# A change to a kernel

A Trainium2 kernel in Tile for eight cores. Each change is traced through the code before it is run; then its result is given, and at the end why.

## The inputs

From the reference program:

~~~python
kernel_name = 'mk_flamingo_gated_d1_seqx_r8_65349a'
~~~

The reference program's inputs, by name, type and shape, before any split over the cores:

~~~text
x: bfloat16 [32, 128, 128]
ctx_1024: bfloat16 [32, 128, 128]
mask_BxS2_ff0: bfloat16 [32, 128]
g_xattn: bfloat16 [1]
g_ffn: bfloat16 [1]
L0_xattn_wq: bfloat16 [128, 128]
L0_xattn_bq: bfloat16 [128]
L0_xattn_wk: bfloat16 [128, 128]
L0_xattn_bk: bfloat16 [128]
L0_xattn_wv: bfloat16 [128, 128]
L0_xattn_bv: bfloat16 [128]
L0_xattn_wo: bfloat16 [128, 128]
L0_xattn_bo: bfloat16 [128]
L0_ffn_gate_w: bfloat16 [128, 8]
L0_ffn_w1: bfloat16 [8, 128, 512]
L0_ffn_w3: bfloat16 [8, 128, 512]
L0_ffn_w2: bfloat16 [8, 512, 128]
~~~

## The kernel

This version passes the check below.

~~~python
from contextlib import ExitStack
import numpy as np
import ml_dtypes
import concourse.bass as bass
from concourse import mybir
from concourse.libnrt import PhysicalAddress, get_dma_mask_from_physical, logical_to_physical_core_id
AX = ("core_a", "core_b", "hbm")
BF = mybir.dt.bfloat16
F32 = mybir.dt.float32
U32 = mybir.dt.uint32
ALU = mybir.AluOpType
ACT = mybir.ActivationFunctionType
NB, S, D, H, DK, E, F = 4, 128, 128, 16, 8, 8, 512
NC = F // 128
def input_shard_spec():
    return {"x": (AX, None, None), "ctx_1024": (AX, None, None), "mask_BxS2_ff0": (AX, None)}
def send_mask(src, dst):
    full = get_dma_mask_from_physical(src, dst)
    engines = [i for i in range(16) if full >> i & 1]
    if len(engines) > 8:
        engines = engines[::2]
    return sum(1 << i for i in engines)
def constants():
    i = np.arange(128)
    window = (np.abs(i[:, None] - i[None, :]) <= 32) | (i[:, None] < 16) | (i[None, :] < 16)
    neg = np.where(window, 0.0, -1e30)
    cb = np.concatenate([np.eye(128), neg], 1).astype(ml_dtypes.bfloat16)
    hm = ((i[:, None] // 8) % 4 == np.arange(4)[None, :]).astype(np.float32)
    io = np.tile(np.arange(8, dtype=np.float32), (128, 1))
    cf = np.concatenate([np.eye(128, dtype=np.float32), hm, io], 1).astype(np.float32)
    return cb, cf
class Plan:
    def __init__(self, slots, hop=0.18):
        self.ops, self.slots, self.hop, self.log = [], slots, hop, []
    def op(self, key, eng, us, deps, fn, acq=(), rel=(), lead=0.0):
        self.ops.append((key, eng, us, tuple(deps), fn, tuple(acq), tuple(rel), lead))
    def run(self, start):
        end, free, left = dict(start), {}, list(self.ops)
        pools = {t: [0.0] * n for t, n in self.slots.items()}
        while left:
            best = None
            for i, (key, eng, us, deps, fn, acq, rel, lead) in enumerate(left):
                if any(d not in end for d in deps):
                    continue
                if any(len(pools[t]) < acq.count(t) for t in acq):
                    continue
                t0 = max([free.get(eng, 0.0)] + [end[d] + self.hop for d in deps]
                         + [sorted(pools[t])[acq.count(t) - 1] + self.hop for t in acq])
                if best is None or t0 - lead < best[0] - 1e-9:
                    best = (t0 - lead, t0, i)
            _, t0, i = best
            key, eng, us, deps, fn, acq, rel, _ = left.pop(i)
            self.log.append((t0, us, eng, key))
            for t in acq:
                pools[t].remove(min(pools[t]))
            end[key] = free[eng] = t0 + us
            for t in rel:
                pools[t].append(end[key])
            fn()
        return end
def kernel(tc, ins, outs):
    nc = tc.nc
    out = outs[0]
    ov = out.rearrange("(r b) t d -> b t r d", b=NB)
    cb_np, cf_np = constants()
    cb_d, cf_d = nc.inline_tensor(cb_np, name="const_bf"), nc.inline_tensor(cf_np, name="const_f32")
    V, A, P, T, SP = nc.vector, nc.scalar, nc.gpsimd, nc.tensor, nc.sync
    with (
        tc.sbuf_pool(name="const", bufs=1) as cst,
        tc.sbuf_pool(name="work", bufs=3) as wk,
        tc.psum_pool(name="big", bufs=5) as pbig,
        tc.psum_pool(name="misc", bufs=3) as pmisc,
    ):
        def sb(shape, dt, name):
            return cst.tile(shape, dt, name=name)
        X = [sb([128, 2, D], BF, f"X{h}") for h in range(2)]
        C = sb([128, NB, D], BF, "C")
        IDB, NEG, CF = sb([128, 128], BF, "IDB"), sb([128, 128], BF, "NEG"), sb([128, 140], F32, "CF")
        WQ, WK, WV, WO = (sb([128, 128], BF, n) for n in ("WQ", "WK", "WV", "WO"))
        GW, MK = sb([128, 8], BF, "GW"), sb([128, NB], BF, "MK")
        BQ, BK, BV = (sb([128, 1], BF, n) for n in ("BQ", "BK", "BV"))
        BO, GG = sb([1, 128], BF, "BO"), sb([128, 2], BF, "GG")
        W1, W3 = sb([128, E, F], BF, "W1"), sb([128, E, F], BF, "W3")
        W2 = sb([128, E, NC, D], BF, "W2")
        HALF, ONES, warm = sb([128, 2], F32, "HALF"), sb([1, 128], BF, "ONES"), sb([128, 2], F32, "warm")
        V.memset(HALF[:], -0.5)
        V.memset(ONES[:], 1.0)
        V.memset(warm[:], 1.0)
        P.tensor_tensor(warm[:], warm[:], HALF[:], ALU.pow)
        xv = ins["x"].rearrange("b t d -> t b d")
        SP.dma_start(out=X[0][:], in_=xv[:, 0:2])
        A.dma_start(out=C[:], in_=ins["ctx_1024"].rearrange("b t d -> t b d"))
        SP.dma_start(out=IDB[:], in_=cb_d[:, 0:128])
        SP.dma_start(out=X[1][:], in_=xv[:, 2:4])
        A.dma_start(out=WK[:], in_=ins["L0_xattn_wk"][:])
        SP.dma_start(out=BK[:], in_=ins["L0_xattn_bk"][:].unsqueeze(1))
        SP.dma_start(out=WQ[:], in_=ins["L0_xattn_wq"][:])
        SP.dma_start(out=BQ[:], in_=ins["L0_xattn_bq"][:].unsqueeze(1))
        SP.dma_start(out=CF[:], in_=cf_d[:])
        SP.dma_start(out=NEG[:], in_=cb_d[:, 128:256])
        SP.dma_start(out=WV[:], in_=ins["L0_xattn_wv"][:])
        SP.dma_start(out=MK[:], in_=ins["mask_BxS2_ff0"].rearrange("b s -> s b"))
        SP.dma_start(out=BV[:], in_=ins["L0_xattn_bv"][:].unsqueeze(1))
        SP.dma_start(out=WO[:], in_=ins["L0_xattn_wo"][:])
        SP.dma_start(out=BO[:], in_=ins["L0_xattn_bo"][:].unsqueeze(0))
        SP.dma_start(out=GG[:, 0:1], in_=ins["g_xattn"][:].unsqueeze(0).broadcast_to([128, 1]))
        SP.dma_start(out=GG[:, 1:2], in_=ins["g_ffn"][:].unsqueeze(0).broadcast_to([128, 1]))
        SP.dma_start(out=GW[:], in_=ins["L0_ffn_gate_w"][:])
        for lo, hi in ((0, 2), (2, 8)):
            SP.dma_start(out=W1[:, lo:hi], in_=ins["L0_ffn_w1"][lo:hi].rearrange("e d f -> d e f"))
            SP.dma_start(out=W3[:, lo:hi], in_=ins["L0_ffn_w3"][lo:hi].rearrange("e d f -> d e f"))
            SP.dma_start(out=W2[:, lo:hi], in_=ins["L0_ffn_w2"][lo:hi].rearrange("e (p c) d -> p e c d", c=NC))
        IDF, HM, IOT = CF[:, 0:128], CF[:, 128:132], CF[:, 132:140]
        G = [sb([128, 8, D], BF, f"G{b}") for b in range(NB)]
        A.activation(warm[:], HALF[:], ACT.Exp)
        for b in range(NB):
            V.memset(G[b][:], 0.0)
        CT, XT = sb([128, NB, 128], BF, "CT"), sb([128, NB, 128], BF, "XT")
        KT, QT = sb([128, NB, 128], BF, "KT"), sb([128, NB, 128], BF, "QT")
        QX, VX = sb([128, NB, 4, 128], BF, "QX"), sb([128, NB, H, DK + 1], BF, "VX")
        XN = sb([128, NB, D], BF, "XN")
        st, mv, rs = sb([128, NB, 6], F32, "st"), sb([128, NB, 2], F32, "mv"), sb([128, NB], F32, "rs")
        TG, EM, TGH = sb([128, 2], F32, "TG"), sb([128, NB], F32, "EM"), sb([128, 1], F32, "TGH")
        X1, BVB = sb([128, NB, D], F32, "XRES"), sb([128, 128], BF, "BVB")
        BR, WOF, GWF = sb([128, 128], F32, "BR"), sb([128, 128], F32, "WOF"), sb([128, 8], F32, "GWF")
        RD = sb([128, NB, H], F32, "RD")
        ACC, ACC2 = sb([128, NB, D], F32, "ACC"), sb([128, NB, D], F32, "ACC2")
        NT, GWT = sb([128, NB, 128], BF, "NT"), sb([128, NB, E], F32, "GWT")
        PT = [sb([128, 4, 4, 128], BF, f"PT{b}") for b in range(NB)]
        R = sb([128, NB, D], BF, "R")
        SCALE = float(1.0 / np.sqrt(DK))
        t = {}
        plan = Plan({"b": 5, "m": 3})
        op = plan.op
        def rstd(dst, var):
            P.tensor_scalar(dst, var, 1e-5, None, ALU.add)
            P.tensor_tensor(dst, dst, HALF[:, 0:dst.shape[1]], ALU.pow)
        def psum(key, pool, tag, shape, dt=F32):
            t[key] = pool.tile(shape, dt, name=key.rstrip("0123456789_"), tag=tag)
            return t[key]
        def bn(h):
            for b in (2 * h, 2 * h + 1):
                V.bn_stats(st[:, b], X[h][:, b - 2 * h])
            for b in (2 * h, 2 * h + 1):
                V.bn_aggr(mv[:, b], st[:, b])
        def xn(h):
            for b in (2 * h, 2 * h + 1):
                V.tensor_scalar(XN[:, b], X[h][:, b - 2 * h], mv[:, b, 0:1], rs[:, b:b + 1], ALU.subtract, ALU.mult)
        def xt(h):
            p = psum(f"xt{h}", pmisc, "m", [128, 2, 128], BF)
            for b in (2 * h, 2 * h + 1):
                T.transpose(p[:, b - 2 * h], XN[:, b], IDB[:])
        def qx(h):
            hb = slice(2 * h, 2 * h + 2)
            for v in range(4):
                V.tensor_scalar(QX[:, hb, v], QT[:, hb], HM[:, v:v + 1], None, ALU.mult)
        def ct():
            p = psum("ct", pmisc, "m", [128, NB, 128], BF)
            for b in range(NB):
                T.transpose(p[:, b], C[:, b], IDB[:])
        def vmm():
            p = psum("v", pbig, "b", [128, NB, 128])
            for b in range(NB):
                T.matmul(p[:, b], CT[:, b], WV[:], start=True, stop=True)
        def vx():
            for b in range(NB):
                V.tensor_scalar(VX[:, b, :, 0:DK], t["v"][:, b].rearrange("p (h k) -> p h k", h=H), EM[:, b:b + 1], None, ALU.mult)
        def brow():
            p = psum("br", pmisc, "m", [128, 128])
            T.matmul(p[:], BVB[:], WO[:], start=True, stop=False)
            T.matmul(p[:], ONES[:], BO[:], start=False, stop=True)
        op("bn0", "V", 0.62, ["x0"], lambda: bn(0), lead=0.5)
        op("rs0", "P", 0.95, ["bn0"], lambda: rstd(rs[:, 0:2], mv[:, 0:2, 1]))
        op("ct", "T", 0.43, ["c"], ct, ["m"], lead=0.3)
        op("CT", "V", 0.35, ["ct"], lambda: V.tensor_copy(CT[:], t["ct"][:]), (), ["m"], lead=0.2)
        op("k", "T", 0.45, ["CT", "wk"], lambda: T.matmul(psum("k", pbig, "b", [128, NB, 128])[:], WK[:], CT[:], start=True, stop=True), ["b"], lead=0.3)
        op("KT", "A", 0.57, ["k", "bk"], lambda: A.activation(KT[:], t["k"][:], ACT.Identity, bias=BK[:]), (), ["b"], lead=0.3)
        op("bn1", "V", 0.62, ["x1"], lambda: bn(1))
        op("xn0", "V", 0.45, ["rs0"], lambda: xn(0), lead=0.4)
        op("rs1", "P", 0.95, ["bn1"], lambda: rstd(rs[:, 2:4], mv[:, 2:4, 1]))
        for h in range(2):
            hb = slice(2 * h, 2 * h + 2)
            if h == 1:
                op("xn1", "V", 0.45, ["rs1"], lambda: xn(1), lead=0.3)
            op(f"xt{h}", "T", 0.25, [f"xn{h}"], lambda h=h: xt(h), ["m"], lead=0.4)
            op(f"XT{h}", "V", 0.2, [f"xt{h}"], lambda h=h, hb=hb: V.tensor_copy(XT[:, hb], t[f"xt{h}"][:]), (), ["m"], lead=0.4)
            op(f"q{h}", "T", 0.25, [f"XT{h}", "wq"], lambda h=h, hb=hb: T.matmul(psum(f"q{h}", pbig, "b", [128, 2, 128])[:], WQ[:], XT[:, hb], start=True, stop=True), ["b"], lead=0.4)
            op(f"QT{h}", "A", 0.36, [f"q{h}", "bq"], lambda h=h, hb=hb: A.activation(QT[:, hb], t[f"q{h}"][:], ACT.Identity, bias=BQ[:]), (), ["b"], lead=0.3)
            op(f"qx{h}", "V", 0.8, [f"QT{h}", "cf"], lambda h=h: qx(h), lead=0.4)
        def smask(b, g):
            T.matmul(psum(f"s{b}_{g}", pbig, "b", [128, 4, 128])[:], IDB[:], NEG[:].unsqueeze(1).broadcast_to([128, 4, 128]), start=True, stop=False)
        def scores(b):
            for g in range(4):
                rows = slice(32 * g, 32 * g + 32)
                T.matmul(t[f"s{b}_{g}"][:], KT[rows, b], QX[rows, b], start=False, stop=True)
        def attn_ops(b):
            for g in range(4):
                op(f"mask{b}{g}", "T", 0.43 if b == 0 else 0.3, ["neg"], lambda g=g: smask(b, g), ["b"])
            op(f"sc{b}", "T", 0.5, [f"mask{b}{g}" for g in range(4)] + [f"qx{b // 2}", "KT"], lambda: scores(b), lead=0.5)
            for g in range(4):
                op(f"exp{b}{g}", "A", 0.48, [f"sc{b}"], lambda g=g: A.activation(PT[b][:, g], t[f"s{b}_{g}"][:], ACT.Exp, scale=SCALE), (), ["b"], lead=0.2)
        def attend_ops(b):
            w = {}
            def pv():
                fp = psum(f"fp{b}", pmisc, "m", [128, 512])
                w["o"] = fp[:, 0:144].rearrange("p (h k) -> p h k", h=H)
                w["ot"], w["w"], w["n"], w["l"] = fp[:, 144:272], fp[:, 272:400], fp[:, 0:128], fp[:, 400:408]
                for h in range(H):
                    T.matmul(w["o"][:, h], PT[b][:, h // 4, h % 4], VX[:, b, h], start=True, stop=True)
            def tile(n, shape, dt=F32):
                w[n] = wk.tile(shape, dt, name=n)
                return w[n][:]
            k = f"exp{b}3"
            def seq(name, eng, us, fn, extra=(), acq=(), rel=()):
                nonlocal k
                op(f"{name}{b}", eng, us, [k, *extra], fn, acq, rel, lead=0.3 - 0.03 * b)
                k = f"{name}{b}"
            seq("pv", "T", 0.6, pv, ["VX"], ["m"])
            seq("rd", "V", 0.17, lambda: V.reciprocal(RD[:, b], w["o"][:, :, DK]))
            seq("O", "V", 0.2, lambda: V.tensor_tensor(tile("O", [128, H, DK]), w["o"][:, :, 0:DK], RD[:, b].unsqueeze(2).broadcast_to([128, H, DK]), ALU.mult))
            seq("ot", "T", 0.2, lambda: T.transpose(w["ot"], w["O"][:].rearrange("p h k -> p (h k)"), IDF))
            seq("OT", "V", 0.2, lambda: V.tensor_copy(tile("OT", [128, 128]), w["ot"]))
            seq("wo", "T", 0.4, lambda: T.matmul(w["w"], w["OT"][:], WOF[:], start=True, stop=True), ["WOF"])
            seq("x2", "V", 0.27, lambda: V.scalar_tensor_tensor(ACC[:, b], w["w"], TG[:, 0:1], X1[:, b], ALU.mult, ALU.add), ["X1"])
            seq("st", "V", 0.2, lambda: V.bn_stats(tile("st2", [128, 6]), ACC[:, b]))
            seq("mv", "V", 0.08, lambda: V.bn_aggr(tile("mv2", [128, 2]), w["st2"][:]))
            seq("r2", "P", 0.8, lambda: rstd(tile("rs2", [128, 1]), w["mv2"][:, 1:2]))
            seq("N2", "V", 0.26, lambda: V.tensor_scalar(tile("N2", [128, 128]), ACC[:, b], w["mv2"][:, 0:1], w["rs2"][:], ALU.subtract, ALU.mult))
            seq("n", "T", 0.2, lambda: T.transpose(w["n"], w["N2"][:], IDF))
            seq("NT", "V", 0.2, lambda: V.tensor_copy(NT[:, b], w["n"]))
            seq("NTF", "V", 0.2, lambda: V.tensor_copy(tile("NTF", [128, 128]), w["n"]))
            seq("l", "T", 0.15, lambda: T.matmul(w["l"], w["NTF"][:], GWF[:], start=True, stop=True), ["WOF"])
            seq("lg", "V", 0.08, lambda: V.tensor_copy(tile("lg", [128, 8]), w["l"]), (), (), ["m"])
            seq("top", "V", 0.08, lambda: V.max(tile("top", [128, 8]), w["lg"][:]))
            op(f"dl{b}", "P", 0.15, [k], lambda: P.tensor_tensor(tile("dl", [128, 1]), w["top"][:, 0:1], w["top"][:, 1:2], ALU.subtract))
            seq("idx", "V", 0.08, lambda: V.max_index(tile("idx", [128, 8], U32), w["top"][:], w["lg"][:]))
            seq("idf", "P", 0.13, lambda: P.tensor_copy(tile("idf", [128, 2]), w["idx"][:, 0:2]))
            op(f"th{b}", "A", 0.1, [f"dl{b}"], lambda: A.activation(tile("th", [128, 1]), w["dl"][:], ACT.Tanh, scale=0.5))
            def weights():
                ww = tile("ww", [128, 2])
                P.tensor_scalar(ww[:, 0:1], w["th"][:], 1.0, TGH[:], ALU.add, ALU.mult)
                P.tensor_tensor(ww[:, 1:2], TG[:, 1:2], ww[:, 0:1], ALU.subtract)
                P.tensor_scalar(tile("g0", [128, 8]), IOT, w["idf"][:, 0:1], ww[:, 0:1], ALU.is_equal, ALU.mult)
                P.tensor_scalar(tile("g1", [128, 8]), IOT, w["idf"][:, 1:2], ww[:, 1:2], ALU.is_equal, ALU.mult)
                P.tensor_tensor(GWT[:, b], w["g0"][:], w["g1"][:], ALU.add)
            seq("gw", "P", 1.3, weights, [f"th{b}", "TGH"])
        attn_ops(0)
        op("EM", "A", 0.1, ["mk"], lambda: A.activation(EM[:], MK[:], ACT.Exp))
        op("TG", "A", 0.1, ["gg"], lambda: A.activation(TG[:], GG[:], ACT.Tanh))
        op("v", "T", 0.4, ["CT", "wv"], vmm, ["b"])
        op("VX", "V", 1.0, ["v", "EM"], vx, (), ["b"])
        op("VX1", "P", 0.3, ["EM"], lambda: P.tensor_copy(VX[:, :, :, DK], EM[:].unsqueeze(2).broadcast_to([128, NB, H])))
        attn_ops(1)
        op("BVB", "P", 0.23, ["wo"], lambda: P.tensor_copy(BVB[:], BV[:].broadcast_to([128, 128])))
        op("WOF", "P", 0.4, ["wo", "gw"], lambda: (P.tensor_copy(WOF[:], WO[:]), P.tensor_copy(GWF[:], GW[:])))
        op("TGH", "P", 0.2, ["TG"], lambda: P.tensor_scalar(TGH[:], TG[:, 1:2], 0.5, None, ALU.mult))
        op("br", "T", 0.3, ["BVB"], brow, ["m"])
        op("BR", "V", 0.26, ["br", "TG"], lambda: V.tensor_scalar(BR[:], t["br"][:], TG[:, 0:1], None, ALU.mult), (), ["m"])
        op("X1", "P", 1.3, ["BR"], lambda: [P.tensor_tensor(X1[:, 2 * h:2 * h + 2], X[h][:], BR[:].unsqueeze(1).broadcast_to([128, 2, 128]), ALU.add) for h in range(2)])
        attend_ops(0)
        attn_ops(2)
        attend_ops(1)
        attn_ops(3)
        attend_ops(2)
        attend_ops(3)
        def expert_ops(b, e):
            w = {}
            w1v = W1[:, e].rearrange("d (p c) -> d c p", c=NC)
            w3v = W3[:, e].rearrange("d (p c) -> d c p", c=NC)
            def hmm(name, wv):
                w[name] = pbig.tile([128, NC, 128], F32, name=name, tag="b")
                for c in range(NC):
                    T.matmul(w[name][:, c], wv[:, c], NT[:, b], start=True, stop=True)
            def silu():
                w["sl"] = wk.tile([128, NC, 128], BF, name="sl")
                A.activation(w["sl"][:], w["h1"][:], ACT.Silu)
            def hh():
                w["hh"] = wk.tile([128, NC, 128], BF, name="hh")
                V.tensor_tensor(w["hh"][:], w["h3"][:], w["sl"][:], ALU.mult)
            def ymm():
                w["y"] = pmisc.tile([128, 128], F32, name="y", tag="m")
                for c in range(NC):
                    T.matmul(w["y"][:], w["hh"][:, c], W2[:, e, c], start=(c == 0), stop=(c == NC - 1))
            n = f"{b}{e}"
            op(f"h1{n}", "T", 0.27, [f"NT{b}"], lambda: hmm("h1", w1v), ["b"])
            op(f"h3{n}", "T", 0.27, [f"h1{n}"], lambda: hmm("h3", w3v), ["b"])
            op(f"sl{n}", "A", 0.48, [f"h1{n}", "exp33"] + ([] if n == "00" else ["sl00"]), silu, (), ["b"])
            op(f"hh{n}", "V", 0.6, [f"h3{n}", f"sl{n}"], hh, (), ["b"])
            op(f"y{n}", "T", 0.27, [f"hh{n}"], ymm, ["m"])
            gw = GWT[:, b, e:e + 1]
            if e in (0, 2, 4):
                op(f"z{n}", "V", 0.26, [f"y{n}", f"gw{b}"], lambda: V.scalar_tensor_tensor(ACC[:, b], w["y"][:], gw, ACC[:, b], ALU.mult, ALU.add), (), ["m"])
            elif e == 7:
                op(f"z{n}", "V", 0.26, [f"y{n}", f"S{b}"], lambda: V.scalar_tensor_tensor(R[:, b], w["y"][:], gw, ACC[:, b], ALU.mult, ALU.add), (), ["m"])
            else:
                def scaled():
                    w["ya"] = wk.tile([128, 128], F32, name="ya") if e > 1 else None
                    A.activation(w["ya"][:] if e > 1 else ACC2[:, b], w["y"][:], ACT.Copy, scale=gw)
                op(f"z{n}", "A", 0.25, [f"y{n}", f"gw{b}"], scaled, (), ["m"])
                if e > 1:
                    op(f"a{n}", "P", 0.41, [f"z{n}"], lambda: P.tensor_tensor(ACC2[:, b], ACC2[:, b], w["ya"][:], ALU.add))
            if e == 6:
                op(f"S{b}", "P", 0.41, [f"a{n}", f"z{b}4"], lambda: P.tensor_tensor(ACC[:, b], ACC[:, b], ACC2[:, b], ALU.add))
        with ExitStack() as stack:
            cc = None
            def open_collective():
                nonlocal cc
                cc = stack.enter_context(tc.collective(replica_groups=[list(range(8))], shared_outs=[g[:] for g in G], sems=NB))
            def send(b):
                for arm in tc.SwitchCoreId([mybir.EngineType.Pool]):
                    rank = arm.logical % 8
                    if rank == 0:
                        cc.wait_entry_barrier(synchronizes=[G[b][:]])
                        cc.wait_inc(cc.sems[b], 7 * 8, acquire=[G[b][:]])
                    else:
                        root = logical_to_physical_core_id(arm.logical - rank, arm.node_id_4, trn_type="TRN2")
                        pa = PhysicalAddress.from_phys(root, node_id=arm.node_id_4)
                        cc.remote_dma(G[b][:, rank, :], R[:, b], remote_sem=cc.sems[b], pid=pa.pnc,
                                      routing_id=pa.rid, dma_engine_mask=send_mask(arm.pa.phys, root))
                SP.dma_start(out=ov[b][:, 0], in_=R[:, b])
                SP.dma_start(out=ov[b][:, 1:8], in_=G[b][:, 1:8])
            for b in range(NB):
                for e in range(E):
                    expert_ops(b, e)
                op(f"send{b}", "P", 1.0, [f"z{b}7", "coll"], lambda b=b: send(b))
            op("coll", "P", 0.6, ["X1"], open_collective)
            eng = mybir.EngineType
            stack.enter_context(tc.manual_schedule(engines={eng.PE, eng.Activation, eng.DVE, eng.Pool}))
            plan.run({"x0": 2.43, "c": 3.37, "x1": 3.9, "wk": 3.6, "bk": 4.1, "wq": 4.5, "bq": 5.0, "cf": 5.4, "neg": 5.8,
                      "wv": 6.0, "mk": 6.6, "wo": 7.2, "gg": 8.2, "gw": 8.7})
~~~

## The check

Each version is built for the chip and then run in the instruction-level simulator with its race detector on. The run must end, and the outputs must be finite and agree with the reference within bounds. A version can fail by a data race, a semaphore race, a deadlock, NaN or inf, wrong values, a read of memory that it has not written, or a refusal by the build. The simulator fills memory that was never written with NaN and refuses most reads of bytes that still belong to an earlier tile. Tile gives a tile its slot at its first write; tiles of one tag take their slots in the order in which the code first writes them, while other ready work may be reordered; a deadlock over slots is found when the kernel is built.

## Change 1, to the kernel above

~~~diff
--- before.py
+++ after.py
@@ -24,42 +24,71 @@
     i = np.arange(128)
     window = (np.abs(i[:, None] - i[None, :]) <= 32) | (i[:, None] < 16) | (i[None, :] < 16)
     neg = np.where(window, 0.0, -1e30)
-    cb = np.concatenate([np.eye(128), neg], 1).astype(ml_dtypes.bfloat16)
+    cb = np.concatenate([np.eye(128), neg, window], 1).astype(ml_dtypes.bfloat16)
     hm = ((i[:, None] // 8) % 4 == np.arange(4)[None, :]).astype(np.float32)
     io = np.tile(np.arange(8, dtype=np.float32), (128, 1))
-    cf = np.concatenate([np.eye(128, dtype=np.float32), hm, io], 1).astype(np.float32)
+    hb = (i[:, None] // 8 == np.arange(16)[None, :]).astype(np.float32)
+    nf = (i[:, None] > 0).astype(np.float32)
+    cf = np.concatenate([np.eye(128, dtype=np.float32), hm, io, hb, nf], 1).astype(np.float32)
     return cb, cf
+NCREF, NAMES = [None], []
 class Plan:
-    def __init__(self, slots, hop=0.18):
-        self.ops, self.slots, self.hop, self.log = [], slots, hop, []
-    def op(self, key, eng, us, deps, fn, acq=(), rel=(), lead=0.0):
-        self.ops.append((key, eng, us, tuple(deps), fn, tuple(acq), tuple(rel), lead))
+    TABLE = 1.3
+    def __init__(self, slots, hop=0.19):
+        self.ops, self.slots, self.hop, self.log, self.done = [], slots, hop, [], set()
+    def op(self, key, eng, us, deps, fn, acq=(), rel=(), lead=0.0, tab=None):
+        self.ops.append((key, eng, us, tuple(deps), fn, tuple(acq), tuple(rel), lead, tab))
     def run(self, start):
-        end, free, left = dict(start), {}, list(self.ops)
+        end, free, table = dict(start), {}, "E"
         pools = {t: [0.0] * n for t, n in self.slots.items()}
-        while left:
+        users, need, ready = {}, {}, []
+        for i, o in enumerate(self.ops):
+            need[i] = sum(d not in end for d in o[3])
+            for d in o[3]:
+                users.setdefault(d, []).append(i)
+            if not need[i]:
+                ready.append(i)
+        data = {i: max([end[d] + self.hop for d in self.ops[i][3]] + [0.0]) for i in ready}
+        while ready:
             best = None
-            for i, (key, eng, us, deps, fn, acq, rel, lead) in enumerate(left):
-                if any(d not in end for d in deps):
-                    continue
-                if any(len(pools[t]) < acq.count(t) for t in acq):
-                    continue
-                t0 = max([free.get(eng, 0.0)] + [end[d] + self.hop for d in deps]
-                         + [sorted(pools[t])[acq.count(t) - 1] + self.hop for t in acq])
-                if best is None or t0 - lead < best[0] - 1e-9:
-                    best = (t0 - lead, t0, i)
-            _, t0, i = best
-            key, eng, us, deps, fn, acq, rel, _ = left.pop(i)
-            self.log.append((t0, us, eng, key))
+            for i in ready:
+                key, eng, us, deps, fn, acq, rel, lead, tab = self.ops[i]
+                t0 = max(free.get(eng, 0.0), data[i])
+                if eng == "X":
+                    t0 = data[i]
+                if acq:
+                    if len(pools[acq[0]]) < len(acq):
+                        continue
+                    t0 = max(t0, sorted(pools[acq[0]])[len(acq) - 1] + self.hop)
+                rank = t0 - lead + (self.TABLE if tab and tab != table else 0.0)
+                if best is None or (rank, i) < best[:2]:
+                    best = (rank, i, t0)
+            _, i, t0 = best
+            ready.remove(i)
+            key, eng, us, deps, fn, acq, rel, lead, tab = self.ops[i]
+            if tab and tab != table:
+                table, us = tab, us + self.TABLE
             for t in acq:
                 pools[t].remove(min(pools[t]))
             end[key] = free[eng] = t0 + us
+            if eng == "X":
+                for e in "TAV":
+                    free[e] = max(free.get(e, 0.0), t0) + us
             for t in rel:
                 pools[t].append(end[key])
+            for j in users.get(key, ()):
+                need[j] -= 1
+                if not need[j]:
+                    ready.append(j)
+                    data[j] = max(end[d] + self.hop for d in self.ops[j][3])
+            self.log.append((t0, us, eng, key))
             fn()
+            self.done.add(key)
         return end
 def kernel(tc, ins, outs):
     nc = tc.nc
+    NCREF[0] = nc
+    NAMES.clear()
     out = outs[0]
     ov = out.rearrange("(r b) t d -> b t r d", b=NB)
     cb_np, cf_np = constants()
@@ -67,7 +96,8 @@
     V, A, P, T, SP = nc.vector, nc.scalar, nc.gpsimd, nc.tensor, nc.sync
     with (
         tc.sbuf_pool(name="const", bufs=1) as cst,
-        tc.sbuf_pool(name="work", bufs=3) as wk,
+        tc.sbuf_pool(name="work", bufs=16) as wk,
+        tc.sbuf_pool(name="safe", bufs=1) as sf,
         tc.psum_pool(name="big", bufs=5) as pbig,
         tc.psum_pool(name="misc", bufs=3) as pmisc,
     ):
@@ -75,42 +105,46 @@
             return cst.tile(shape, dt, name=name)
         X = [sb([128, 2, D], BF, f"X{h}") for h in range(2)]
         C = sb([128, NB, D], BF, "C")
-        IDB, NEG, CF = sb([128, 128], BF, "IDB"), sb([128, 128], BF, "NEG"), sb([128, 140], F32, "CF")
+        IDB, MW, CF = sb([128, 128], BF, "IDB"), sb([128, 256], BF, "MW"), sb([128, 157], F32, "CF")
+        NEG, WIN = MW[:, 0:128], MW[:, 128:256]
         WQ, WK, WV, WO = (sb([128, 128], BF, n) for n in ("WQ", "WK", "WV", "WO"))
         GW, MK = sb([128, 8], BF, "GW"), sb([128, NB], BF, "MK")
         BQ, BK, BV = (sb([128, 1], BF, n) for n in ("BQ", "BK", "BV"))
         BO, GG = sb([1, 128], BF, "BO"), sb([128, 2], BF, "GG")
         W1, W3 = sb([128, E, F], BF, "W1"), sb([128, E, F], BF, "W3")
         W2 = sb([128, E, NC, D], BF, "W2")
+        BIG = sb([128, 1], F32, "BIG")
         HALF, ONES, warm = sb([128, 2], F32, "HALF"), sb([1, 128], BF, "ONES"), sb([128, 2], F32, "warm")
         V.memset(HALF[:], -0.5)
         V.memset(ONES[:], 1.0)
+        V.memset(BIG[:], 1e9)
         V.memset(warm[:], 1.0)
-        P.tensor_tensor(warm[:], warm[:], HALF[:], ALU.pow)
         xv = ins["x"].rearrange("b t d -> t b d")
         SP.dma_start(out=X[0][:], in_=xv[:, 0:2])
         A.dma_start(out=C[:], in_=ins["ctx_1024"].rearrange("b t d -> t b d"))
+        P.dma_start(out=BK[:], in_=ins["L0_xattn_bk"][:].unsqueeze(1))
         SP.dma_start(out=IDB[:], in_=cb_d[:, 0:128])
+        A.dma_start(out=WK[:], in_=ins["L0_xattn_wk"][:])
         SP.dma_start(out=X[1][:], in_=xv[:, 2:4])
-        A.dma_start(out=WK[:], in_=ins["L0_xattn_wk"][:])
-        SP.dma_start(out=BK[:], in_=ins["L0_xattn_bk"][:].unsqueeze(1))
+        P.dma_start(out=BQ[:], in_=ins["L0_xattn_bq"][:].unsqueeze(1))
         SP.dma_start(out=WQ[:], in_=ins["L0_xattn_wq"][:])
-        SP.dma_start(out=BQ[:], in_=ins["L0_xattn_bq"][:].unsqueeze(1))
+        SP.dma_start(out=MW[:], in_=cb_d[:, 128:384])
+        P.dma_start(out=GG[:, 0:1], in_=ins["g_xattn"][:].unsqueeze(0).broadcast_to([128, 1]))
+        P.dma_start(out=GG[:, 1:2], in_=ins["g_ffn"][:].unsqueeze(0).broadcast_to([128, 1]))
+        P.tensor_tensor(warm[:], warm[:], HALF[:], ALU.pow)
         SP.dma_start(out=CF[:], in_=cf_d[:])
-        SP.dma_start(out=NEG[:], in_=cb_d[:, 128:256])
         SP.dma_start(out=WV[:], in_=ins["L0_xattn_wv"][:])
         SP.dma_start(out=MK[:], in_=ins["mask_BxS2_ff0"].rearrange("b s -> s b"))
         SP.dma_start(out=BV[:], in_=ins["L0_xattn_bv"][:].unsqueeze(1))
         SP.dma_start(out=WO[:], in_=ins["L0_xattn_wo"][:])
         SP.dma_start(out=BO[:], in_=ins["L0_xattn_bo"][:].unsqueeze(0))
-        SP.dma_start(out=GG[:, 0:1], in_=ins["g_xattn"][:].unsqueeze(0).broadcast_to([128, 1]))
-        SP.dma_start(out=GG[:, 1:2], in_=ins["g_ffn"][:].unsqueeze(0).broadcast_to([128, 1]))
         SP.dma_start(out=GW[:], in_=ins["L0_ffn_gate_w"][:])
-        for lo, hi in ((0, 2), (2, 8)):
-            SP.dma_start(out=W1[:, lo:hi], in_=ins["L0_ffn_w1"][lo:hi].rearrange("e d f -> d e f"))
-            SP.dma_start(out=W3[:, lo:hi], in_=ins["L0_ffn_w3"][lo:hi].rearrange("e d f -> d e f"))
-            SP.dma_start(out=W2[:, lo:hi], in_=ins["L0_ffn_w2"][lo:hi].rearrange("e (p c) d -> p e c d", c=NC))
-        IDF, HM, IOT = CF[:, 0:128], CF[:, 128:132], CF[:, 132:140]
+        for lo in range(0, E, 2):
+            es = slice(lo, lo + 2)
+            SP.dma_start(out=W1[:, es], in_=ins["L0_ffn_w1"][es].rearrange("e d f -> d e f"))
+            SP.dma_start(out=W3[:, es], in_=ins["L0_ffn_w3"][es].rearrange("e d f -> d e f"))
+            SP.dma_start(out=W2[:, es], in_=ins["L0_ffn_w2"][es].rearrange("e (p c) d -> p e c d", c=NC))
+        IDF, HM, IOT, HB, NF = CF[:, 0:128], CF[:, 128:132], CF[:, 132:140], CF[:, 140:156], CF[:, 156:157]
         G = [sb([128, 8, D], BF, f"G{b}") for b in range(NB)]
         A.activation(warm[:], HALF[:], ACT.Exp)
         for b in range(NB):
@@ -123,12 +157,17 @@
         TG, EM, TGH = sb([128, 2], F32, "TG"), sb([128, NB], F32, "EM"), sb([128, 1], F32, "TGH")
         X1, BVB = sb([128, NB, D], F32, "XRES"), sb([128, 128], BF, "BVB")
         BR, WOF, GWF = sb([128, 128], F32, "BR"), sb([128, 128], F32, "WOF"), sb([128, 8], F32, "GWF")
+        BQF = sb([128, 1], F32, "BQF")
         RD = sb([128, NB, H], F32, "RD")
         ACC, ACC2 = sb([128, NB, D], F32, "ACC"), sb([128, NB, D], F32, "ACC2")
         NT, GWT = sb([128, NB, 128], BF, "NT"), sb([128, NB, E], F32, "GWT")
         PT = [sb([128, 4, 4, 128], BF, f"PT{b}") for b in range(NB)]
         R = sb([128, NB, D], BF, "R")
-        SCALE = float(1.0 / np.sqrt(DK))
+        OA = [sb([128, H, DK], F32, f"OA{b}") for b in range(NB)]
+        kmax, qmax, bound = sb([128, 1], F32, "kmax"), sb([128, 2], F32, "qmax"), sb([128, 1], F32, "bound")
+        mok, mba, mbb = (sb([128, NB], F32, n) for n in ("mok", "mba", "mbb"))
+        fits, fit = sb([1, 20], F32, "fits"), sb([1, 1], mybir.dt.int32, "fit")
+        SCALE, SAFE = float(1.0 / np.sqrt(DK)), 75.0
         t = {}
         plan = Plan({"b": 5, "m": 3})
         op = plan.op
@@ -154,6 +193,11 @@
             hb = slice(2 * h, 2 * h + 2)
             for v in range(4):
                 V.tensor_scalar(QX[:, hb, v], QT[:, hb], HM[:, v:v + 1], None, ALU.mult)
+        def qbias(h, hb):
+            if h == 0:
+                A.activation(QT[:, hb], t["q0"][:], ACT.Identity, bias=BQ[:])
+            else:
+                V.tensor_scalar(QT[:, hb], t["q1"][:], BQF[:], None, ALU.add)
         def ct():
             p = psum("ct", pmisc, "m", [128, NB, 128], BF)
             for b in range(NB):
@@ -163,12 +207,13 @@
             for b in range(NB):
                 T.matmul(p[:, b], CT[:, b], WV[:], start=True, stop=True)
         def vx():
-            for b in range(NB):
-                V.tensor_scalar(VX[:, b, :, 0:DK], t["v"][:, b].rearrange("p (h k) -> p h k", h=H), EM[:, b:b + 1], None, ALU.mult)
+            V.tensor_tensor(VX[:, :, :, 0:DK], t["v"][:].rearrange("p b (h k) -> p b h k", h=H),
+                            EM[:].unsqueeze(2).unsqueeze(3).broadcast_to([128, NB, H, DK]), ALU.mult)
         def brow():
             p = psum("br", pmisc, "m", [128, 128])
             T.matmul(p[:], BVB[:], WO[:], start=True, stop=False)
             T.matmul(p[:], ONES[:], BO[:], start=False, stop=True)
+        op("BQF", "P", 0.12, ["bq"], lambda: P.tensor_copy(BQF[:], BQ[:]))
         op("bn0", "V", 0.62, ["x0"], lambda: bn(0), lead=0.5)
         op("rs0", "P", 0.95, ["bn0"], lambda: rstd(rs[:, 0:2], mv[:, 0:2, 1]))
         op("ct", "T", 0.43, ["c"], ct, ["m"], lead=0.3)
@@ -185,20 +230,111 @@
             op(f"xt{h}", "T", 0.25, [f"xn{h}"], lambda h=h: xt(h), ["m"], lead=0.4)
             op(f"XT{h}", "V", 0.2, [f"xt{h}"], lambda h=h, hb=hb: V.tensor_copy(XT[:, hb], t[f"xt{h}"][:]), (), ["m"], lead=0.4)
             op(f"q{h}", "T", 0.25, [f"XT{h}", "wq"], lambda h=h, hb=hb: T.matmul(psum(f"q{h}", pbig, "b", [128, 2, 128])[:], WQ[:], XT[:, hb], start=True, stop=True), ["b"], lead=0.4)
-            op(f"QT{h}", "A", 0.36, [f"q{h}", "bq"], lambda h=h, hb=hb: A.activation(QT[:, hb], t[f"q{h}"][:], ACT.Identity, bias=BQ[:]), (), ["b"], lead=0.3)
+            op(f"QT{h}", "AV"[h], 0.36, [f"q{h}", "BQF" if h else "bq"], lambda h=h, hb=hb: qbias(h, hb), (), ["b"], lead=0.3)
             op(f"qx{h}", "V", 0.8, [f"QT{h}", "cf"], lambda h=h: qx(h), lead=0.4)
+        X_ = mybir.AxisListType.X
+        def mask_bad():
+            P.tensor_scalar(mba[:], MK[:], -20.0, None, ALU.is_ge)
+            P.tensor_scalar(mbb[:], MK[:], 9.0, None, ALU.is_le)
+            P.tensor_tensor(mba[:], mba[:], mbb[:], ALU.mult)
+            P.tensor_scalar(mbb[:], MK[:], -1000.0, NF, ALU.is_le, ALU.mult)
+            P.tensor_tensor(mba[:], mba[:], mbb[:], ALU.add)
+            P.tensor_scalar(mok[:], mba[:], -1.0, 1.0, ALU.mult, ALU.add)
+        def bounds():
+            p = psum("row", pmisc, "m", [1, 20])
+            T.matmul(p[:, 0:16], bound[:], HB, start=True, stop=True)
+            T.matmul(p[:, 16:20], BIG[:], mok[:], start=True, stop=True)
+        op("mbad", "P", 1.2, ["mk", "cf"], mask_bad)
+        op("kmax", "V", 0.6, ["KT"], lambda: V.reduce_max(kmax[:], KT[:].rearrange("p b t -> p (b t)"), X_, apply_absolute_value=True))
+        for h in range(2):
+            op(f"qmax{h}", "V", 0.34, [f"QT{h}"], lambda h=h: V.reduce_max(
+                qmax[:, h:h + 1], QT[:, 2 * h:2 * h + 2].rearrange("p b t -> p (b t)"), X_, apply_absolute_value=True))
+        op("bound", "V", 0.2, ["kmax", "qmax0", "qmax1"], lambda: V.scalar_tensor_tensor(
+            bound[:], qmax[:, 0:1], qmax[:, 1:2], kmax[:], ALU.max, ALU.mult), lead=0.4)
+        op("row", "T", 0.2, ["bound", "mbad"], bounds, ["m"], lead=0.4)
+        op("fits", "V", 0.08, ["row"], lambda: V.tensor_scalar(fits[:], t["row"][:], SAFE / SCALE, None, ALU.is_le), (), ["m"], lead=0.4)
+        op("fit", "V", 0.08, ["fits"], lambda: V.tensor_reduce(fit[:], fits[:], X_, ALU.min), lead=0.4)
+        def safe_attention(scratch):
+            def stile(name, shape, dt=F32):
+                return sf.tile(shape, dt, name=name)
+            def sps(shape):
+                if len(shape) == 2:
+                    return scratch[:, 0:shape[1]]
+                return scratch[:, 0:shape[1] * shape[2]].rearrange("p (a b) -> p a b", a=shape[1])
+            for b in range(NB):
+                mk = stile("s_mk", [128, 128])
+                V.tensor_copy(mk[:], MK[:, b:b + 1].broadcast_to([128, 128]))
+                mp = sps([128, 128])
+                T.matmul(mp, mk[:], IDF, start=True, stop=True)
+                add = stile("s_add", [128, 128])
+                V.scalar_tensor_tensor(add[:], NEG, 3.3e8, mp, ALU.mult, ALU.add)
+                vp = sps([128, 128])
+                T.matmul(vp, CT[:, b], WV[:], start=True, stop=True)
+                vr = stile("s_v", [128, 128], BF)
+                V.tensor_copy(vr[:], vp)
+                o = stile("s_o", [128, 128])
+                for g in range(4):
+                    rows = slice(32 * g, 32 * g + 32)
+                    sp = sps([128, 4, 128])
+                    for v in range(4):
+                        T.matmul(sp[:, v], QX[rows, b, v], KT[rows, b], start=True, stop=True)
+                    s = stile("s_s", [128, 4, 128])
+                    mx, dn = stile("s_mx", [128, 4]), stile("s_dn", [128, 4])
+                    V.scalar_tensor_tensor(s[:], sp, SCALE, add[:].unsqueeze(1).broadcast_to([128, 4, 128]), ALU.mult, ALU.add)
+                    V.reduce_max(mx[:], s[:], X_)
+                    V.tensor_tensor(s[:], s[:], mx[:].unsqueeze(2).broadcast_to([128, 4, 128]), ALU.subtract)
+                    A.activation(s[:], s[:], ACT.Exp)
+                    V.tensor_reduce(dn[:], s[:], X_, ALU.add)
+                    V.reciprocal(dn[:], dn[:])
+                    V.tensor_tensor(s[:], s[:], dn[:].unsqueeze(2).broadcast_to([128, 4, 128]), ALU.mult)
+                    pp = sps([128, 4, 128])
+                    for v in range(4):
+                        T.transpose(pp[:, v], s[:, v], IDF)
+                    ps = stile("s_p", [128, 4, 128], BF)
+                    V.tensor_copy(ps[:], pp)
+                    op_ = sps([128, 4, DK])
+                    for v in range(4):
+                        h = 4 * g + v
+                        T.matmul(op_[:, v], ps[:, v], vr[:, DK * h:DK * h + DK], start=True, stop=True)
+                    V.tensor_copy(o[:, rows], op_.rearrange("p v k -> p (v k)"))
+                otp = sps([128, 128])
+                T.transpose(otp, o[:], IDF)
+                ot = stile("s_ot", [128, 128])
+                V.tensor_copy(ot[:], otp)
+                wp = sps([128, 128])
+                T.matmul(wp, ot[:], WOF[:], start=True, stop=True)
+                V.scalar_tensor_tensor(X1[:, b], wp, TG[:, 0:1], X1[:, b], ALU.mult, ALU.add)
+        def guard():
+            ok = nc.values_load(fit[0:1, 0:1], engines=(mybir.EngineType.PE, mybir.EngineType.Activation, mybir.EngineType.DVE))
+            scratch = pmisc.tile([128, 512], F32, name="safe_ps", tag="m")
+            with tc.If(ok == 0, preferred_fallthrough_block=False):
+                safe_attention(scratch)
+                V.memset(OA[0][:], 0.0)
+                V.memset(QX[:], 0.0)
+                V.memset(VX[:, :, :, 0:DK], 0.0)
+                V.memset(VX[:, :, :, DK], 1.0)
+                for b in range(1, NB):
+                    for g in range(4):
+                        if f"exp{b}{g}" in plan.done:
+                            V.memset(PT[b][:, g], 1.0)
+                        elif f"s{'aabb'[g]}{b}" in plan.done:
+                            V.memset(t[f"s{b}_{g}"][:], 0.0)
+        op("guard", "X", 0.6, ["fit", "O0", "X1", "VX", "VX1", "qx1", "WOF"], guard, ["m"], ["m"])
         def smask(b, g):
-            T.matmul(psum(f"s{b}_{g}", pbig, "b", [128, 4, 128])[:], IDB[:], NEG[:].unsqueeze(1).broadcast_to([128, 4, 128]), start=True, stop=False)
-        def scores(b):
-            for g in range(4):
+            T.matmul(psum(f"s{b}_{g}", pbig, "b", [128, 4, 128])[:], IDB[:], NEG.unsqueeze(1).broadcast_to([128, 4, 128]), start=True, stop=False)
+        def scores(b, gs):
+            for g in gs:
                 rows = slice(32 * g, 32 * g + 32)
                 T.matmul(t[f"s{b}_{g}"][:], KT[rows, b], QX[rows, b], start=False, stop=True)
         def attn_ops(b):
+            for h in range(2):
+                gs = (2 * h, 2 * h + 1)
+                for g in gs:
+                    op(f"mask{b}{g}", "T", 0.43 if b == 0 else 0.25, ["neg"], lambda g=g: smask(b, g), ["b"])
+                op(f"s{'ab'[h]}{b}", "T", 0.5 if b == 0 else 0.35, [f"mask{b}{g}" for g in gs] + [f"qx{b // 2}", "KT"],
+                   lambda gs=gs: scores(b, gs), lead=0.5)
             for g in range(4):
-                op(f"mask{b}{g}", "T", 0.43 if b == 0 else 0.3, ["neg"], lambda g=g: smask(b, g), ["b"])
-            op(f"sc{b}", "T", 0.5, [f"mask{b}{g}" for g in range(4)] + [f"qx{b // 2}", "KT"], lambda: scores(b), lead=0.5)
-            for g in range(4):
-                op(f"exp{b}{g}", "A", 0.48, [f"sc{b}"], lambda g=g: A.activation(PT[b][:, g], t[f"s{b}_{g}"][:], ACT.Exp, scale=SCALE), (), ["b"], lead=0.2)
+                op(f"exp{b}{g}", "A", 0.48, [f"s{'aabb'[g]}{b}"], lambda g=g: A.activation(PT[b][:, g], t[f"s{b}_{g}"][:], ACT.Exp, scale=SCALE), (), ["b"], 0.2, "E")
         def attend_ops(b):
             w = {}
             def pv():
@@ -215,20 +351,20 @@
                 nonlocal k
                 op(f"{name}{b}", eng, us, [k, *extra], fn, acq, rel, lead=0.3 - 0.03 * b)
                 k = f"{name}{b}"
-            seq("pv", "T", 0.6, pv, ["VX"], ["m"])
+            seq("pv", "T", 0.42, pv, (["guard"] if b else []) + ["VX", "VX1", f"exp{b}0", f"exp{b}1", f"exp{b}2"], ["m"])
             seq("rd", "V", 0.17, lambda: V.reciprocal(RD[:, b], w["o"][:, :, DK]))
-            seq("O", "V", 0.2, lambda: V.tensor_tensor(tile("O", [128, H, DK]), w["o"][:, :, 0:DK], RD[:, b].unsqueeze(2).broadcast_to([128, H, DK]), ALU.mult))
-            seq("ot", "T", 0.2, lambda: T.transpose(w["ot"], w["O"][:].rearrange("p h k -> p (h k)"), IDF))
+            seq("O", "V", 0.2, lambda: V.tensor_tensor(OA[b][:], w["o"][:, :, 0:DK], RD[:, b].unsqueeze(2).broadcast_to([128, H, DK]), ALU.mult))
+            seq("ot", "T", 0.13, lambda: T.transpose(w["ot"], OA[b][:].rearrange("p h k -> p (h k)"), IDF), ["guard"])
             seq("OT", "V", 0.2, lambda: V.tensor_copy(tile("OT", [128, 128]), w["ot"]))
-            seq("wo", "T", 0.4, lambda: T.matmul(w["w"], w["OT"][:], WOF[:], start=True, stop=True), ["WOF"])
+            seq("wo", "T", 0.26, lambda: T.matmul(w["w"], w["OT"][:], WOF[:], start=True, stop=True), ["WOF"])
             seq("x2", "V", 0.27, lambda: V.scalar_tensor_tensor(ACC[:, b], w["w"], TG[:, 0:1], X1[:, b], ALU.mult, ALU.add), ["X1"])
             seq("st", "V", 0.2, lambda: V.bn_stats(tile("st2", [128, 6]), ACC[:, b]))
             seq("mv", "V", 0.08, lambda: V.bn_aggr(tile("mv2", [128, 2]), w["st2"][:]))
             seq("r2", "P", 0.8, lambda: rstd(tile("rs2", [128, 1]), w["mv2"][:, 1:2]))
             seq("N2", "V", 0.26, lambda: V.tensor_scalar(tile("N2", [128, 128]), ACC[:, b], w["mv2"][:, 0:1], w["rs2"][:], ALU.subtract, ALU.mult))
-            seq("n", "T", 0.2, lambda: T.transpose(w["n"], w["N2"][:], IDF))
+            seq("n", "T", 0.13, lambda: T.transpose(w["n"], w["N2"][:], IDF))
             seq("NT", "V", 0.2, lambda: V.tensor_copy(NT[:, b], w["n"]))
-            seq("NTF", "V", 0.2, lambda: V.tensor_copy(tile("NTF", [128, 128]), w["n"]))
+            seq("NTF", "A", 0.17, lambda: A.copy(tile("NTF", [128, 128]), w["n"]))
             seq("l", "T", 0.15, lambda: T.matmul(w["l"], w["NTF"][:], GWF[:], start=True, stop=True), ["WOF"])
             seq("lg", "V", 0.08, lambda: V.tensor_copy(tile("lg", [128, 8]), w["l"]), (), (), ["m"])
             seq("top", "V", 0.08, lambda: V.max(tile("top", [128, 8]), w["lg"][:]))
@@ -243,18 +379,18 @@
                 P.tensor_scalar(tile("g0", [128, 8]), IOT, w["idf"][:, 0:1], ww[:, 0:1], ALU.is_equal, ALU.mult)
                 P.tensor_scalar(tile("g1", [128, 8]), IOT, w["idf"][:, 1:2], ww[:, 1:2], ALU.is_equal, ALU.mult)
                 P.tensor_tensor(GWT[:, b], w["g0"][:], w["g1"][:], ALU.add)
-            seq("gw", "P", 1.3, weights, [f"th{b}", "TGH"])
+            seq("gw", "P", 1.35, weights, [f"th{b}", "TGH"])
         attn_ops(0)
-        op("EM", "A", 0.1, ["mk"], lambda: A.activation(EM[:], MK[:], ACT.Exp))
+        op("EM", "A", 0.1, ["mk"], lambda: A.activation(EM[:], MK[:], ACT.Exp), tab="E")
         op("TG", "A", 0.1, ["gg"], lambda: A.activation(TG[:], GG[:], ACT.Tanh))
-        op("v", "T", 0.4, ["CT", "wv"], vmm, ["b"])
-        op("VX", "V", 1.0, ["v", "EM"], vx, (), ["b"])
+        op("v", "T", 0.3, ["CT", "wv"], vmm, ["b"])
+        op("VX", "V", 0.61, ["v", "EM"], vx, (), ["b"])
         op("VX1", "P", 0.3, ["EM"], lambda: P.tensor_copy(VX[:, :, :, DK], EM[:].unsqueeze(2).broadcast_to([128, NB, H])))
         attn_ops(1)
         op("BVB", "P", 0.23, ["wo"], lambda: P.tensor_copy(BVB[:], BV[:].broadcast_to([128, 128])))
         op("WOF", "P", 0.4, ["wo", "gw"], lambda: (P.tensor_copy(WOF[:], WO[:]), P.tensor_copy(GWF[:], GW[:])))
         op("TGH", "P", 0.2, ["TG"], lambda: P.tensor_scalar(TGH[:], TG[:, 1:2], 0.5, None, ALU.mult))
-        op("br", "T", 0.3, ["BVB"], brow, ["m"])
+        op("br", "T", 0.25, ["BVB"], brow, ["m"])
         op("BR", "V", 0.26, ["br", "TG"], lambda: V.tensor_scalar(BR[:], t["br"][:], TG[:, 0:1], None, ALU.mult), (), ["m"])
         op("X1", "P", 1.3, ["BR"], lambda: [P.tensor_tensor(X1[:, 2 * h:2 * h + 2], X[h][:], BR[:].unsqueeze(1).broadcast_to([128, 2, 128]), ALU.add) for h in range(2)])
         attend_ops(0)
@@ -282,13 +418,13 @@
                 for c in range(NC):
                     T.matmul(w["y"][:], w["hh"][:, c], W2[:, e, c], start=(c == 0), stop=(c == NC - 1))
             n = f"{b}{e}"
-            op(f"h1{n}", "T", 0.27, [f"NT{b}"], lambda: hmm("h1", w1v), ["b"])
-            op(f"h3{n}", "T", 0.27, [f"h1{n}"], lambda: hmm("h3", w3v), ["b"])
-            op(f"sl{n}", "A", 0.48, [f"h1{n}", "exp33"] + ([] if n == "00" else ["sl00"]), silu, (), ["b"])
+            op(f"h1{n}", "T", 0.27, [f"NT{b}", f"w1{e // 2}"], lambda: hmm("h1", w1v), ["b"], lead=0.0)
+            op(f"h3{n}", "T", 0.27, [f"h1{n}", f"w3{e // 2}"], lambda: hmm("h3", w3v), ["b"], lead=0.0)
+            op(f"sl{n}", "A", 0.48, [f"h1{n}"], silu, (), ["b"], 0.0, "S")
             op(f"hh{n}", "V", 0.6, [f"h3{n}", f"sl{n}"], hh, (), ["b"])
-            op(f"y{n}", "T", 0.27, [f"hh{n}"], ymm, ["m"])
+            op(f"y{n}", "T", 0.27, [f"hh{n}", f"w2{e // 2}"], ymm, ["m"])
             gw = GWT[:, b, e:e + 1]
-            if e in (0, 2, 4):
+            if e in (0, 2):
                 op(f"z{n}", "V", 0.26, [f"y{n}", f"gw{b}"], lambda: V.scalar_tensor_tensor(ACC[:, b], w["y"][:], gw, ACC[:, b], ALU.mult, ALU.add), (), ["m"])
             elif e == 7:
                 op(f"z{n}", "V", 0.26, [f"y{n}", f"S{b}"], lambda: V.scalar_tensor_tensor(R[:, b], w["y"][:], gw, ACC[:, b], ALU.mult, ALU.add), (), ["m"])
@@ -298,9 +434,9 @@
                     A.activation(w["ya"][:] if e > 1 else ACC2[:, b], w["y"][:], ACT.Copy, scale=gw)
                 op(f"z{n}", "A", 0.25, [f"y{n}", f"gw{b}"], scaled, (), ["m"])
                 if e > 1:
-                    op(f"a{n}", "P", 0.41, [f"z{n}"], lambda: P.tensor_tensor(ACC2[:, b], ACC2[:, b], w["ya"][:], ALU.add))
+                    op(f"a{n}", "P", 0.41, [f"z{n}", f"z{b}1"], lambda: P.tensor_tensor(ACC2[:, b], ACC2[:, b], w["ya"][:], ALU.add))
             if e == 6:
-                op(f"S{b}", "P", 0.41, [f"a{n}", f"z{b}4"], lambda: P.tensor_tensor(ACC[:, b], ACC[:, b], ACC2[:, b], ALU.add))
+                op(f"S{b}", "P", 0.41, [f"a{b}3", f"a{b}4", f"a{b}5", f"a{n}", f"z{b}0", f"z{b}2"], lambda: P.tensor_tensor(ACC[:, b], ACC[:, b], ACC2[:, b], ALU.add))
         with ExitStack() as stack:
             cc = None
             def open_collective():
@@ -326,5 +462,8 @@
             op("coll", "P", 0.6, ["X1"], open_collective)
             eng = mybir.EngineType
             stack.enter_context(tc.manual_schedule(engines={eng.PE, eng.Activation, eng.DVE, eng.Pool}))
-            plan.run({"x0": 2.43, "c": 3.37, "x1": 3.9, "wk": 3.6, "bk": 4.1, "wq": 4.5, "bq": 5.0, "cf": 5.4, "neg": 5.8,
-                      "wv": 6.0, "mk": 6.6, "wo": 7.2, "gg": 8.2, "gw": 8.7})
+            arrive = {"x0": 2.43, "c": 3.37, "x1": 3.9, "wk": 3.6, "bk": 3.6, "wq": 4.2, "neg": 4.5, "bq": 4.3, "cf": 4.9,
+                      "wv": 5.2, "mk": 5.7, "wo": 6.4, "gg": 5.7, "gw": 7.1}
+            for i in range(12):
+                arrive[("w1", "w3", "w2")[i % 3] + str(i // 3)] = 8.0 + 0.78 * i
+            plan.run(arrive)
~~~

### Trace

1. Hunks in order.
- `constants`: `cb` becomes 384 columns, `cf` 157.
- `Plan.run`: ready list, table cost, engine key "X", `done`.
- Pools: `work` goes from 3 to 16 buffers, `safe` is new; PSUM stays 5 + 3.
- Loads: `MW` replaces `NEG`, `BK`, `BQ`, `GG` move to the Pool queue, expert weights load in pairs.
- New tiles: `BIG`, `BQF`, `OA`, `kmax`, `qmax`, `bound`, `mok`, `mba`, `mbb`, `fits`, `fit`.
- Compute: `QT1` on VectorE, `vx` as one instruction, the bound test, `safe_attention`, `guard`, scores in pairs.
- Attention tail: `OA[b]` replaces `O`, `NTF` moves to ScalarE.
- Experts: weight arrival keys, e = 4 moves to the `ACC2` side, new dependencies of `a` and `S`.

2. Constants. Columns of `cf`: 128 + 4 + 8 + 16 + 1 = 157, equal to `CF`'s width. `HB` is 140:156 and `NF` is 156:157. `MW` takes `cb_d[:, 128:384]`, 256 columns; `NEG` is its first half. `WIN` has no reader. The indices close.

3. Space. One `work` set per partition: `OT`, `N2`, `NTF`, `ya` 2048 B, `sl` and `hh` 2048 B, twelve small tags about 384 B; times 16 is about 70 KiB. Constants are near 76 KiB (weights 24, `PT` 16, `G` 8, the rest), `safe` near 6 KiB. About 152 KiB lies well under the 208 KiB that the Trainium skill gives under "SBUF — State Buffer". PSUM is 8 banks of 8.

4. Can the new `run` stall? With `ready` non-empty and nothing acquirable, `best` stays None and unpacking fails. The danger is masks, ready at 4.69 on `neg`, filling the five "b" slots before `k`, `q0` and `q1`. By hand: `ct` 3.56–3.99, `CT` 4.18–4.53, `k` 4.72–5.17 with rank 4.42, ahead of the masks. `xt0` 5.21 (rank 4.81), `mask00` 5.46, `XT0` 5.65–5.85, then `q0` rank 5.64 beats `mask01` at 5.89. `KT` returns k's slot and `QT0` returns q0's.

5. Continuing: `mask01`, `mask02`, `mask03` run 6.29–7.58, four slots held. `kmax` 6.12–6.72, `qx0` 7.03–7.83. `sa0` has rank 7.52 and beats `v` at 7.58; it starts at 8.02. `sb0` follows at 8.52. `exp00` (rank 8.51) returns a slot. `xt1` 9.02, `v` 9.27, and `q1` near 9.85 with rank 9.45 beats `mask10` at 9.57, with a slot free. So every projection that the scores depend on gets a slot.

6. Later trips. Masks tie in index order, so pairs fill in order. For experts, `sl` frees `h1` without `h3`; `hh` frees `h3` without an "m" slot. The "m" holders `fp1` to `fp3` need no further "m" slot before `lg` frees them. `pv0` holds one, `br` and `row` take and return one, and `guard` takes one. A slot enters `pools` only when its releasing op has been issued, so a first write cannot precede its releaser in code order. No slot cycle.

7. The `work` slots are not in the plan: can the 17th `hh` precede the first `y`? `hh` costs 0.6 on VectorE, so 16 unread ones need more than 9 us with no `y`. The "m" slots are full only while attention tails run, a few microseconds each, and weights arrive by 8.0 + 0.78·11 = 16.58. `sl` is read by its own `hh`, and `ya` appears four times per batch. No pile of 17 is evident, and 16 is far looser than the former 3.

8. New operands. `vx`: three free dimensions [4,16,8]; output steps 144, 9, 1; input 1 is `EM` with steps 1, 0, 0; one PSUM input. `QT1`: fp32 scalar `BQF`, written by `P.tensor_copy` under key "BQF", which `QT1` lists. `kmax` and `qmax` reduce bf16 SBUF data along the free axis into fp32. GpSimd's `mask_bad` touches SBUF only. All are legal by the engine rules.

9. `bounds`: [128,1] by [128,16] into columns 0:16, [128,1] by [128,4] into 16:20. Both start a group in one bank. The Trainium skill page "PSUM — Partial Sum Buffer" says a start clears bits and not data, and each group is one matmul on disjoint columns. All 20 values are written before `fits` reads them. `fit` is int32, the minimum of zeros and ones; it is not a summation.

10. `guard` reads `fit[0:1, 0:1]` on PE, ACT and DVE. The branch holds only `V`, `T`, `A` instructions, so omitting Pool misses no instruction. How the builder counts semaphores across the branch is not printed. Pool's writers of the tiles used (`X1`, `VX` column `DK`, `WOF`) are in its dependencies: `"X1", "VX", "VX1", "qx1", "WOF"`.

11. Is the branch legal and finite if taken? `scratch` is one bank, 4·128 fp32 = 2048 B. Each `sps` view is written by PE and read by VectorE before its reuse; Tile orders a bank's accesses. `NEG` times 3.3e8 is about -3.3e38, inside fp32. `safe` tiles have one buffer, and each new first write comes after the old tile's last reader in the loop body, as with `s_mk` after its matmul.

12. Does the branch spoil batches 1 to 3 on rejoining? Finished exponentials are set to 1, issued but unread scores to 0, and future scores use zeroed `QX`. Masked entries give exp = 0 and others 1. `VX` is 0 with denominators 1, so `RD` is finite and `OA` zero; `X1` already carries the attention. `OA[0]` is zeroed after `O0`, and `ot0` lists `guard`. In a `t[...]` memset the tile is still live, since its `exp` is not issued.

13. If not taken, values are the former ones: `X1` untouched, `OA[b]` as `O` was. `bound` covers sum |q||k| per head against 75/SCALE, about 212, with finite exponentials. `pv` now lists `VX1` and all four exponentials.

14. Experts: `z{b}1` writes `ACC2` first and every `a` lists it, so no add meets unwritten bytes. `S` lists `a3`, `a4`, `a5`, `a6`, `z0`, `z2`; e = 7 lists `S`. All eight experts enter once. `NTF` on ScalarE reads the bank after `NT`, chained by `seq`, and `l` waits on it; different engines on one bank remain ordered.

15. Loads on the Pool queue: `BK`, `BQ`, `GG` keep dtype, and each is a plain or broadcast source. The pow `warm` follows `V.memset(warm[:], 1.0)`. The collective and sends are unaltered; `z{b}7` still precedes `send{b}`.

16. Weighing: the riskiest new access is the conditional rewriting of `X1`, `QX`, `VX` and `PT`, closed by guard's dependency list and by `["guard"]` on `pv` and `ot`. Slot exhaustion closes at the `q1` timing of step 5. What remains is the branch inside the manual schedule, whose semaphores the builder makes. The forecast is a pass.

Verdict before the run: it passes the check (chance of passing: 73 in 100).

### Result

The version passed the check.

## Why change 1 passed

A near version deadlocked:

~~~text
concourse.bass_interp.DeadlockException: Deadlock detected!
Tile safe_ps_375 (needed by I-372, BassTileConditionalBlock from kernel.py::307) is waiting for a slot of tag 'm' of pool 'misc' (bufs=3); only 1 of that tag's slots is held (by fp_311), but this control-flow block can't start until as many are free as its body uses.
If the tiles on a line above must be live at the same time, raise bufs= for their tag or give some of them another tag.
Core 0, ins I-908, InstMatmult from kernel.py::354 deadlocked waiting for instruction I-893, InstMemset from kernel.py::309 to complete in instruction I-908
[cut]
~~~

From that version to this one (the hunks that bear on the fault; one other is left out):

~~~diff
--- before.py
+++ after.py
@@ -255,20 +255,22 @@
         op("fits", "V", 0.08, ["row"], lambda: V.tensor_scalar(fits[:], t["row"][:], SAFE / SCALE, None, ALU.is_le), (), ["m"], lead=0.4)
         op("fit", "V", 0.08, ["fits"], lambda: V.tensor_reduce(fit[:], fits[:], X_, ALU.min), lead=0.4)
-        def safe_attention():
+        def safe_attention(scratch):
             def stile(name, shape, dt=F32):
                 return sf.tile(shape, dt, name=name)
             def sps(shape):
-                return pmisc.tile(shape, F32, name="safe_ps", tag="m")
+                if len(shape) == 2:
+                    return scratch[:, 0:shape[1]]
+                return scratch[:, 0:shape[1] * shape[2]].rearrange("p (a b) -> p a b", a=shape[1])
             for b in range(NB):
                 mk = stile("s_mk", [128, 128])
                 V.tensor_copy(mk[:], MK[:, b:b + 1].broadcast_to([128, 128]))
                 mp = sps([128, 128])
-                T.matmul(mp[:], mk[:], IDF, start=True, stop=True)
+                T.matmul(mp, mk[:], IDF, start=True, stop=True)
                 add = stile("s_add", [128, 128])
-                V.scalar_tensor_tensor(add[:], NEG, 3.3e8, mp[:], ALU.mult, ALU.add)
+                V.scalar_tensor_tensor(add[:], NEG, 3.3e8, mp, ALU.mult, ALU.add)
                 vp = sps([128, 128])
-                T.matmul(vp[:], CT[:, b], WV[:], start=True, stop=True)
+                T.matmul(vp, CT[:, b], WV[:], start=True, stop=True)
                 vr = stile("s_v", [128, 128], BF)
-                V.tensor_copy(vr[:], vp[:])
+                V.tensor_copy(vr[:], vp)
                 o = stile("s_o", [128, 128])
                 for g in range(4):
@@ -290,21 +292,22 @@
                         T.transpose(pp[:, v], s[:, v], IDF)
                     ps = stile("s_p", [128, 4, 128], BF)
-                    V.tensor_copy(ps[:], pp[:])
+                    V.tensor_copy(ps[:], pp)
                     op_ = sps([128, 4, DK])
                     for v in range(4):
                         h = 4 * g + v
                         T.matmul(op_[:, v], ps[:, v], vr[:, DK * h:DK * h + DK], start=True, stop=True)
-                    V.tensor_copy(o[:, rows], op_[:].rearrange("p v k -> p (v k)"))
+                    V.tensor_copy(o[:, rows], op_.rearrange("p v k -> p (v k)"))
                 otp = sps([128, 128])
-                T.transpose(otp[:], o[:], IDF)
+                T.transpose(otp, o[:], IDF)
                 ot = stile("s_ot", [128, 128])
-                V.tensor_copy(ot[:], otp[:])
+                V.tensor_copy(ot[:], otp)
                 wp = sps([128, 128])
-                T.matmul(wp[:], ot[:], WOF[:], start=True, stop=True)
-                V.scalar_tensor_tensor(X1[:, b], wp[:], TG[:, 0:1], X1[:, b], ALU.mult, ALU.add)
+                T.matmul(wp, ot[:], WOF[:], start=True, stop=True)
+                V.scalar_tensor_tensor(X1[:, b], wp, TG[:, 0:1], X1[:, b], ALU.mult, ALU.add)
         def guard():
             ok = nc.values_load(fit[0:1, 0:1], engines=(mybir.EngineType.PE, mybir.EngineType.Activation, mybir.EngineType.DVE))
+            scratch = pmisc.tile([128, 512], F32, name="safe_ps", tag="m")
             with tc.If(ok == 0, preferred_fallthrough_block=False):
-                safe_attention()
+                safe_attention(scratch)
                 V.memset(OA[0][:], 0.0)
                 V.memset(QX[:], 0.0)
@@ -317,5 +320,5 @@
                         elif f"s{'aabb'[g]}{b}" in plan.done:
                             V.memset(t[f"s{b}_{g}"][:], 0.0)
-        op("guard", "X", 0.6, ["fit", "O0", "X1", "VX", "VX1", "qx1", "WOF"], guard)
+        op("guard", "X", 0.6, ["fit", "O0", "X1", "VX", "VX1", "qx1", "WOF"], guard, ["m"], ["m"])
         def smask(b, g):
             T.matmul(psum(f"s{b}_{g}", pbig, "b", [128, 4, 128])[:], IDB[:], NEG.unsqueeze(1).broadcast_to([128, 4, 128]), start=True, stop=False)
~~~

The riskiest place is the "m" slots around `guard`. `pv0` allocates `fp0`, and only `lg0` returns that slot. Between them `ot0` lists `"guard"`, because the branch may rewrite `OA[0]`. So one of three "m" slots is held whenever `guard` runs.

The passing code needs one more: `scratch = pmisc.tile([128, 512], F32, name="safe_ps", tag="m")` stands before `tc.If`, `sps` only slices it, and the op declares `["m"], ["m"]`. One held plus one leaves one spare: `scratch` gets its slot at its first write, inside the block, and the body uses no other "m" slot.

The near version called `pmisc.tile(..., tag="m")` in every `sps`, inside the block, and the plan declared nothing for `guard`. The message states the deciding rule: the block "can't start until as many are free as its body uses". With 1 slot "held (by fp_311)", two were free, so the body's need exceeds two, which with `bufs=3` means all three. The block waited for `fp`; `fp` waited through `lg0` and `ot0` for the block. The message names I-908 waiting for the memset I-893: counted from the hunk headers, line 309 is `V.memset(OA[0][:], 0.0)`, and line 354, counted on from there, is the `ot` transpose, which for `OA[0]` is `ot0`. The build-time failure gives no program. The taken branch's values are not shown by the printed result.

On a chip. No chip run of this version is shown, and a pass in the simulator leaves that open.

The trace in hindsight. The forecast was right. Step 6 decided it: `guard` takes one "m" slot beside the one `pv0` holds, and three exist. It listed only `fp1` to `fp3` as needing no further slot, and did not follow `fp0`, whose release through `lg0` lies behind `guard`; nor did it name the rule for a block's slots, so the risk was closed only in part. The planned times of steps 4 and 5 and the 70 KiB of step 3 recount correctly. Step 7 rested on an estimate of a pile of `hh` tiles, and step 10 on unseen builder handling of the branch; the build and run settle both for this input.

To carry over. When a conditional block allocates tiles from a tag, add the slots its whole body uses to those held by tiles whose release waits on that block, and compare with `bufs`. Here one scratch tile, declared before the `If` and sliced inside, kept the sum at two of three.
